# A change to a kernel

A Trainium2 kernel in raw Bass. Each change is traced through the code before it is run; then its result is given, and at the end why.

## The inputs

From the reference program:

~~~python
kernel_name = 'mk_seq_preln_d1_jaxref_r8_f7ae14'
_drawn_inputs = setup_inputs
def setup_inputs(seed: int=0):
    np.random.seed(seed)
    _w = jnp.asarray
    def _L0_attn_setup():
        import jax, jax.numpy as jnp
        import numpy as np
        DIM = 128
        HEADS = 16
        NEG = 10000000000.0
        def split_heads(v, heads):
            b, s, d = v.shape
            hd = d // heads
            v = v.reshape(b, s, hd, heads)
            return jnp.transpose(v, (0, 3, 1, 2))
        def merge_heads(v):
            b, h, s, hd = v.shape
            v = jnp.transpose(v, (0, 2, 3, 1))
            return v.reshape(b, s, h * hd)
        key = jax.random.key(seed)
        kx, kq, kk, kv, ko = jax.random.split(key, 5)
        x = jax.random.normal(kx, (2, 256, DIM), dtype=jnp.float32)
        qw = 0.05 * jax.random.normal(kq, (DIM, DIM), dtype=jnp.float32)
        kw = 0.05 * jax.random.normal(kk, (DIM, DIM), dtype=jnp.float32)
        vw = 0.05 * jax.random.normal(kv, (DIM, DIM), dtype=jnp.float32)
        ow = 0.05 * jax.random.normal(ko, (DIM, DIM), dtype=jnp.float32)
        return {'x': x, 'qw': qw, 'kw': kw, 'vw': vw, 'ow': ow}
    _L0_attn_in = _L0_attn_setup()
    def _L0_ffn_setup():
        import jax, jax.numpy as jnp
        import numpy as np
        D_MODEL, D_FF, N_EXPERTS, TOP_K = (128, 512, 8, 2)
        B, S = (2, 256)
        key = jax.random.key(seed)
        ks = jax.random.split(key, 7)
        scale = 0.02
        return {'x': jax.random.normal(ks[0], (B, S, D_MODEL), dtype=jnp.float32), 'W1': jax.random.normal(ks[1], (N_EXPERTS, D_MODEL, D_FF), dtype=jnp.float32) * scale, 'b1': jnp.zeros((N_EXPERTS, D_FF), dtype=jnp.float32), 'W2': jax.random.normal(ks[2], (N_EXPERTS, D_FF, D_MODEL), dtype=jnp.float32) * scale, 'b2': jnp.zeros((N_EXPERTS, D_MODEL), dtype=jnp.float32), 'Wg': jax.random.normal(ks[3], (D_MODEL, N_EXPERTS), dtype=jnp.float32) * scale, 'bg': jnp.zeros((N_EXPERTS,), dtype=jnp.float32)}
    _L0_ffn_in = _L0_ffn_setup()
    _d = {'L0_attn_x': _L0_attn_in['x'], 'L0_attn_qw': _L0_attn_in['qw'], 'L0_attn_kw': _L0_attn_in['kw'], 'L0_attn_vw': _L0_attn_in['vw'], 'L0_attn_ow': _L0_attn_in['ow'], 'L0_ffn_W1': _L0_ffn_in['W1'], 'L0_ffn_b1': _L0_ffn_in['b1'], 'L0_ffn_W2': _L0_ffn_in['W2'], 'L0_ffn_b2': _L0_ffn_in['b2'], 'L0_ffn_Wg': _L0_ffn_in['Wg'], 'L0_ffn_bg': _L0_ffn_in['bg']}
    _x0 = _d['L0_attn_x']
    _d['L0_attn_x'] = jax.random.normal(jax.random.fold_in(jax.random.key(seed), 1), (4, 512, 128), dtype=_x0.dtype)
    del _x0
    return _d
def setup_inputs(seed=0):
    import zlib
    import numpy as np
    out = dict(_drawn_inputs(seed))
    spreads = {'L0_ffn_b1': (0.0, 0.461), 'L0_ffn_b2': (0.0, 0.1), 'L0_ffn_bg': (0.0, 0.1)}
    factors = {'L0_attn_qw': 8.0, 'L0_attn_kw': 8.0}
    for name, (base, spread) in spreads.items():
        noise = np.random.default_rng([zlib.crc32(name.encode()), seed]).standard_normal(out[name].shape)
        drawn = base * np.exp(spread * noise) if base else spread * noise
        out[name] = jnp.asarray(drawn.astype(out[name].dtype))
    for name, factor in factors.items():
        out[name] = (out[name] * factor).astype(out[name].dtype)
    return out
~~~

## The kernel

This version passes the check below. Parts that the changes do not touch are left out, as marked.

~~~python
import math
from contextlib import ExitStack
import concourse.bass as bass
from concourse import mybir
F32 = mybir.dt.float32
F32R = mybir.dt.float32r
BF16 = mybir.dt.bfloat16
ALU = mybir.AluOpType
ACT = mybir.ActivationFunctionType
AX_X = mybir.AxisListType.X
P = 128
BATCHES, SEQ = 4, 512
TILES = SEQ // P
HEADS, HD = 16, 8
R = 4
GROUPS = HEADS // R
STEPS = BATCHES * GROUPS
EXPERTS, FF = 8, 512
FT = FF // P
SCALE = float(P) ** -0.5
EPS = 1e-5
MASKED = -1e30
LAG = 3
UNITS = BATCHES * FT
LAST_PAIR = EXPERTS // 2 - 1
PT_WIDTH = [SEQ - P * j for j in range(TILES)]
PT_AT = [R * sum(PT_WIDTH[:j]) for j in range(TILES)]
PT_SIZE = R * sum(PT_WIDTH)
SHIFTED = [(j, (r,)) for j in (0, 1) for r in range(R)] + [(j, pair) for j in (2, 3) for pair in ((0, 1), (2, 3))]
NSH = len(SHIFTED)
LAST_UNIT = {3: 0, 7: 1, 9: 2, 11: 3}
RING = 3
SCORES = [(r, tiles) for r in range(R) for tiles in ((0, 1), (2,), (3,))]
NSC = len(SCORES)
SCORES_BEFORE = [sum(len(tiles) for _, tiles in SCORES[:i]) for i in range(NSC + 1)]
NMAX = SCORES_BEFORE[NSC]
AHEAD = 0
PV_SLOT = {0: 0, 2: 1, 4: 2, 6: 3}
CHOICES = 13
FIRST_STEP = -4
def batch_at(n, offset):
    b, rest = divmod(n - offset, GROUPS)
    return b if rest == 0 and 0 <= b < BATCHES else None
# ... lines 44 to 46 left out
    def per_batch(name, offset, *parts):
        b = batch_at(n, offset)
        if b is not None:
            events.extend((name, b, i) for i in parts or (None,))
# ... lines 51 to 64 left out
                per_batch(name, offset, *parts)
    return events
PER_BATCH = [
    ("ln1_stats", -4, 0, 0), ("ln1_stats", -4, 1, 1), ("ln1_stats", -4, 2, 2), ("ln1_stats", -4, 3, 3),
    ("ln1_stats", -4, 4, 4), ("ln1_normalise", -4, 4), ("x_transpose", -4, 10),
    ("q_project", -3, 0), ("k_project", -3, 3), ("v_project", 0, 7),
    ("attn_transpose", 5, 8), ("project", 5, 10),
    ("ln2_stats", 5, 11, 0, 1), ("ln2_stats", 6, 0, 2, 3), ("ln2_stats", 6, 1, 4), ("ln2_normalise", 6, 1),
    ("x2_transpose", 6, 6), ("gate", 6, 9), ("choose", 6, 10, 0, 1), ("choose", 6, 11, 2, 3),
    ("choose", 7, 0, 4, 5), ("choose", 7, 1, 6, 7), ("choose", 7, 2, 8, 9), ("choose", 7, 3, 10, 11),
    ("choose", 7, 4, 12), ("gap_power", 7, 4), ("share", 7, 6, 0, 1), ("share", 7, 7, 2, 3), ("share", 7, 8, 4),
    ("weight_transpose", 7, 10),
]
B3, S15 = BATCHES - 1, STEPS - 1
TAIL = {
    -3: [("pv", S15, 0)], -2: [("pv", S15, 1)], -1: [("out_transpose", S15 - 1, None), ("pv", S15, 2)],
    0: [("pv", S15, 3)], 1: [("out_transpose", S15, None)], 2: [("attn_transpose", B3, None)],
    3: [("project", B3, None)] + [("ln2_stats", B3, i) for i in range(5)] + [("ln2_normalise", B3, None)],
    5: [("x2_transpose", B3, None)],
    7: [("gate", B3, None)] + [("choose", B3, i) for i in range(6)],
    8: [("choose", B3, i) for i in range(6, CHOICES)] + [("gap_power", B3, None)],
# ... lines 86 to 88 left out
MAIN = [e for n in range(FIRST_STEP, STEPS) for e in plan(n)]
PLAN = MAIN + [e for l in sorted(TAIL) for e in TAIL[l]]
SHARED = ("max_transpose", "q_project", "k_project", "x2_transpose", "out_transpose", "attn_transpose",
          "gate", "weight_transpose", "v_project", "project", "x_transpose")
LN_USE = {(e[0][:3], e[1]): i + 1 for i, e in enumerate([e for e in PLAN if e[0].endswith("_normalise")])}
SHARED_USE = {(e[0], e[1]): i for i, e in enumerate([e for e in PLAN if e[0] in SHARED])}
def peeled(pair, which):
    return isinstance(pair, int) and pair == which
def build(nc, x, qw, kw, vw, ow, W1, b1, W2, b2, Wg, bg, out):
    with ExitStack() as ctx:
        def sb(name, shape, dt=F32):
            return ctx.enter_context(nc.sbuf_tensor(name, shape, dt))
        def sem(name):
            return ctx.enter_context(nc.semaphore(name))
        q_planes = nc.dram_tensor("q_planes", (2, HEADS, 3, HD, SEQ), F32, kind="Internal").ap()
        k_planes = nc.dram_tensor("k_planes", (2, HEADS, 3, HD, SEQ), F32, kind="Internal").ap()
        weight_rows = nc.dram_tensor("weight_rows", (BATCHES, EXPERTS, SEQ), F32, kind="Internal").ap()
        ident = sb("ident", [P, P])
        causal = sb("causal", [P, SEQ])
        minus_half = sb("minus_half", [P, TILES])
# ... lines 109 to 113 left out
        xs = sb("xs", [P, BATCHES, TILES, P])
        stats = sb("stats", [P, TILES, 6])
        moments = sb("moments", [P, TILES, 2])
        var_eps = sb("var_eps", [P, TILES])
        rstd = sb("rstd", [P, TILES])
        xn = sb("xn", [P, TILES, P])
        xn_t = sb("xn_t", [P, SEQ])
        qk_f = sb("qk_f", [P, 2, SEQ])
        q_hi, q_lo, k_hi, k_lo = (sb(n, [P, SEQ], F32R) for n in ("q_hi", "q_lo", "k_hi", "k_lo"))
        q_stack = sb("q_stack", [P, GROUPS, R, SEQ], F32R)
        k_stack = sb("k_stack", [P, GROUPS, SEQ], F32R)
        v_ones = sb("v_ones", [P, TILES, HEADS, 32])
        row_max = sb("row_max", [P, 2, R * TILES])
        neg_max = sb("neg_max", [R * TILES, 2, P], F32R)
# ... lines 128 to 133 left out
        x2n = sb("x2n", [P, TILES, P])
# ... lines 135 to 153 left out
        banks = ctx.enter_context(nc.psum_tensor("banks", [P, 8, SEQ], F32))
        ps_scores, ps_shifted = banks[:, 0:RING], banks[:, RING:2 * RING]
        ps_pv, ps_shared = banks[:, 6], banks[:, 7]
        ps_y, ps_h, ps_final = banks[:, 0:2], banks[:, 2:2 + FT], banks[:, 6:8]
        x0_loaded, x_loaded = sem("x0_loaded"), sem("x_loaded")
        w_loaded = sem("w_loaded")
        ident_ready, causal_ready, k_stack_set = sem("ident_ready"), sem("causal_ready"), sem("k_stack_set")
        stacks_cleared, v_cleared = sem("stacks_cleared"), sem("v_cleared")
        dve_chain, pool_chain = sem("dve_chain"), sem("pool_chain")
        var_ready, normalised = sem("var_ready"), sem("normalised")
        q_hi_ready, k_hi_ready = sem("q_hi_ready"), sem("k_hi_ready")
        planes_written = sem("planes_written")
        stack_loaded = [sem("stack_loaded_even"), sem("stack_loaded_odd")]
        max_loaded = [sem("max_loaded_even"), sem("max_loaded_odd")]
        scores_ready, max_done = sem("scores_ready"), sem("max_done")
        shared_filled, shared_drained = sem("shared_filled"), sem("shared_drained")
# ... lines 170 to 185 left out
        filled = lambda stage, n: SHARED_USE[stage, n] + 1
# ... lines 187 to 193 left out
        def _(sp):
            sp.dma_start(xs[:, 0], x_tiles[:, 0]).then_inc(x0_loaded, 16)
            for dst, src in ((qw_s, qw), (kw_s, kw), (vw_s, vw), (ow_s, ow), (wg_s, Wg)):
                sp.dma_start(dst[:, :], src).then_inc(w_loaded, 16)
            sp.dma_start(bg_s[:, :], bg.rearrange("(a e) -> a e", a=1).to_broadcast([P, EXPERTS])).then_inc(w_loaded, 16)
            def load_expert(k):
                e, slot = expert_of(k), k % 2
                if k >= 2:
                    sp.wait_ge(acc_done, 1 + BATCHES * (k - 1))
                sp.dma_start(w1_in[:, slot], W1[e]).then_inc(w12_loaded[slot], 16)
                sp.dma_start(w2_in[:, slot], W2[e].rearrange("(f p) d -> p f d", p=P)).then_inc(w12_loaded[slot], 16)
            def load_bias(k):
                e, slot = expert_of(k), k % 2
                sp.dma_start(b1_s[:, slot], b1[e]).then_inc(bias_loaded[slot], 16)
                sp.dma_start(b2_s[:, slot:slot + 1], b2[e]).then_inc(bias_loaded[slot], 16)
            def load_routing(k, batches):
                e, slot = expert_of(k), k % 2
                src = weight_rows[:, e]
                dst = weight_bc[:, slot].rearrange("p (b t) -> p b t", b=BATCHES)
                for b in batches:
                    sp.dma_start(dst[:, b], src[b:b + 1].to_broadcast([P, SEQ])).then_inc(routing_loaded[slot], 16)
            def load_stacks(n):
                b, g = divmod(n, GROUPS)
                if n < GROUPS:
                    sp.wait_ge(stacks_cleared, n + 1)
                    sp.wait_ge(k_stack_set, 1)
                if g == 0:
                    sp.wait_ge(planes_written, 16 * 6 * (b + 1))
                if n >= GROUPS:
                    sp.wait_ge(shifted_ready, NSH * (n - GROUPS + 1))
                for r in range(R):
                    sp.dma_start(q_stack[32 * r:32 * r + 3 * HD, g, r].bitcast(F32),
                                 q_planes[b % 2][R * g + r].rearrange("c i t -> (c i) t"))\
                        .then_inc(stack_loaded[n % 2], 16)
                    sp.dma_start(k_stack[32 * r:32 * r + 3 * HD, g].bitcast(F32),
                                 k_planes[b % 2][R * g + r].rearrange("c i t -> (c i) t"))\
                        .then_inc(stack_loaded[n % 2], 16)
            for stage, n, i in PLAN:
                if stage == "max_transpose":
                    sp.wait_ge(shared_drained, drained(stage, n))
                    for r in range(R):
                        row = 32 * r + 3 * HD
                        sp.dma_start(q_stack[row:row + 1, n % GROUPS, r].bitcast(F32),
                                     neg_max[r * TILES:(r + 1) * TILES, n % 2].bitcast(F32))\
                            .then_inc(max_loaded[n % 2], 16)
                if stage == "k_project":
                    b, par = n, n % 2
                    if b >= 2:
                        sp.wait_ge(stack_loaded[0], 16 * 2 * R * 2 * (b - 1))
                        sp.wait_ge(stack_loaded[1], 16 * 2 * R * 2 * (b - 1))
                    sp.wait_ge(shared_drained, drained("q_project", b))
                    q_dst = q_planes[par].rearrange("h c i t -> c h (i t)")
                    k_dst = k_planes[par].rearrange("h c i t -> c h (i t)")
                    for dst, src in ((q_dst[0], q_hi), (q_dst[1], q_hi), (q_dst[2], q_lo)):
                        sp.dma_start(dst, src[:, :].bitcast(F32)).then_inc(planes_written, 16)
                    sp.wait_ge(shared_drained, drained("k_project", b))
                    for dst, src in ((k_dst[0], k_hi), (k_dst[1], k_lo), (k_dst[2], k_hi)):
                        sp.dma_start(dst, src[:, :].bitcast(F32)).then_inc(planes_written, 16)
                    if b == 0:
                        load_stacks(0)
                        sp.dma_start(xs[:, 1:], x_tiles[:, 1:]).then_inc(x_loaded, 16)
                if (stage, i) == ("scores", 5) and n + 1 < STEPS:
                    load_stacks(n + 1)
                    if n < 2:
                        load_expert(n)
                        load_bias(n)
                if stage == "weight_transpose":
                    if n == BATCHES - 1:
                        sp.wait_ge(weights_written, 16 * n)
                        sp.wait_ge(pv_done, STEPS)
                        load_routing(0, range(n))
                    sp.wait_ge(shared_drained, drained(stage, n))
# ... lines 266 to 275 left out
            for b in range(BATCHES):
                sp.wait_ge(out_ready, b + 1)
                sp.dma_start(out_tiles[:, b], xs[:, b]).then_inc(out_stored, 16)
            sp.wait_ge(out_stored, 16 * BATCHES)
        @block.tensor
        def _(pe):
            def shared(stage, n):
                if SHARED_USE[stage, n]:
                    pe.wait_ge(shared_drained, SHARED_USE[stage, n])
            def attention(stage, n, i):
                if stage == "scores":
                    r, tiles = SCORES[i]
                    unit = NSC * n + i
                    if i == 0:
                        pe.wait_ge(stack_loaded[n % 2], 16 * 2 * R * (n // 2 + 1))
                    if unit >= RING:
                        pe.wait_ge(max_done, maxima(unit - RING + 1))
                    for at, t in enumerate(tiles):
                        width = max(P * (t + 1), 2 * P)
                        last = nc.tensor.matmul(ps_scores[:, unit % RING, 2 * P * at:2 * P * at + width],
                                                q_stack[:, n % GROUPS, r, t * P:(t + 1) * P],
                                                k_stack[:, n % GROUPS, 0:width], start=True, stop=True,
                                                skip_group_check=True)
                    last.then_inc(scores_ready, 1)
                elif stage == "max_transpose":
                    shared(stage, n)
                    pe.wait_ge(max_done, NMAX * (n + 1))
                    nc.tensor.transpose(ps_shared[0:R * TILES, 0:P], row_max[:, n % 2], ident[:, :])\
                        .then_inc(shared_filled, 1)
                elif stage == "shifted":
                    j, heads = SHIFTED[i]
                    unit = NSH * n + i
                    if i == 0:
                        pe.wait_ge(max_loaded[n % 2], 16 * R * (n // 2 + 1))
                    if unit >= RING:
                        pe.wait_ge(exp_done, unit + 1 - RING)
                    q0 = min(P * j, SEQ - 2 * P)
                    for at, r in enumerate(heads):
                        col = at * (SEQ - q0)
                        last = nc.tensor.matmul(ps_shifted[:, unit % RING, col:col + SEQ - q0],
                                                k_stack[:, n % GROUPS, j * P:(j + 1) * P],
                                                q_stack[:, n % GROUPS, r, q0:SEQ], start=True, stop=True,
                                                skip_group_check=True)
                    last.then_inc(shifted_ready, 1)
                elif stage == "pv":
                    j = i
                    pe.wait_ge(causal_done, TILES * n + j + 1)
                    if j == 0:
                        pe.wait_ge(shared_drained, drained("v_project", n // GROUPS))
                        if n:
                            pe.wait_ge(pv_saved, n)
                    for r in range(R):
                        at = PT_AT[j] + r * PT_WIDTH[j]
# ... lines 329 to 332 left out
                    if j == TILES - 1:
                        last.then_inc(pv_done, 1)
                elif stage == "out_transpose":
                    shared(stage, n)
                    pe.wait_ge(pv_saved, n + 1)
                    for t in range(TILES):
                        last = nc.tensor.transpose(ps_shared[:, t * P:(t + 1) * P],
                                                   pv_s[:, n % 2, t * P:(t + 1) * P], ident[:, :])
                    last.then_inc(shared_filled, 1)
                elif stage in ("x_transpose", "attn_transpose", "x2_transpose"):
                    shared(stage, n)
                    src = {"x_transpose": xn, "attn_transpose": attn, "x2_transpose": x2n}[stage]
                    if stage == "attn_transpose":
                        pe.wait_ge(shared_drained, drained("out_transpose", GROUPS * (n + 1) - 1))
                    else:
                        pe.wait_ge(normalised, LN_USE["ln1" if stage == "x_transpose" else "ln2", n])
                    for t in range(TILES):
                        last = nc.tensor.transpose(ps_shared[:, t * P:(t + 1) * P], src[:, t], ident[:, :])
                    last.then_inc(shared_filled, 1)
                elif stage in ("q_project", "k_project"):
                    shared(stage, n)
                    if n == 0:
                        pe.wait_ge(w_loaded, 16 * 6)
                    w = qw_s if stage == "q_project" else kw_s
                    nc.tensor.matmul(ps_shared, w[:, :], xn_t[:, :], start=True, stop=True)\
                        .then_inc(shared_filled, 1)
                elif stage == "v_project":
                    shared(stage, n)
                    for t in range(TILES):
                        last = nc.tensor.matmul(ps_shared[:, t * P:(t + 1) * P], xn_t[:, t * P:(t + 1) * P],
                                                vw_s[:, :], start=True, stop=True, skip_group_check=True)
                    last.then_inc(shared_filled, 1)
                elif stage == "project":
                    shared(stage, n)
                    for t in range(TILES):
                        last = nc.tensor.matmul(ps_shared[:, t * P:(t + 1) * P], attn_t[:, t * P:(t + 1) * P],
                                                ow_s[:, :], start=True, stop=True, skip_group_check=True)
                    last.then_inc(shared_filled, 1)
                elif stage == "gate":
                    shared(stage, n)
                    for t in range(TILES):
                        last = nc.tensor.matmul(ps_shared[:, t * EXPERTS:(t + 1) * EXPERTS],
                                                x2n_t[:, t * P:(t + 1) * P], wg_s[:, :],
                                                start=True, stop=True, skip_group_check=True)
                    last.then_inc(shared_filled, 1)
                elif stage == "weight_transpose":
                    shared(stage, n)
                    pe.wait_ge(weights_ready, n + 1)
                    nc.tensor.transpose(ps_shared[0:EXPERTS * TILES, 0:P],
                                        weights[:, :, :].rearrange("p e t -> p (e t)"), ident[:, :])\
                        .then_inc(shared_filled, 1)
            def up(local, pair):
                unit = UNITS * 2 * pair + local
                k2, b, f = (local // UNITS) % 2, (local // FT) % BATCHES, local % FT
                if local % UNITS == 0:
                    pe.wait_ge(w12_split, 2 * pair + local // UNITS + 1)
                if peeled(pair, 0) and local < UNITS and f == 0:
                    pe.wait_ge(x2_split, b + 1)
                pe.wait_ge(act_done, 2 * unit + 2)
                cols = slice(f * P, (f + 1) * P)
                for i, (w, xx) in enumerate(((w1_hi, x_hi), (w1_hi, x_lo), (w1_lo, x_hi))):
                    last = nc.tensor.matmul(ps_h[:, f], w[:, k2, cols], xx[:, b], start=(i == 0), stop=(i == 2))
                last.then_inc(h_ready, 1)
            def down(local, pair):
                unit = UNITS * 2 * pair + local
                k2, b, f = local // UNITS, (local // FT) % BATCHES, local % FT
                pe.wait_ge(lo_done, unit + 1)
                if f == 0:
                    pe.wait_ge(y_free, 2 * BATCHES * pair + local // FT + 1)
                for i, (w, aa) in enumerate(((w2_hi, act_hi), (w2_hi, act_lo), (w2_lo, act_hi))):
                    last = nc.tensor.matmul(ps_y[:, (local // FT) % 2], w[:, k2, f], aa[:, f],
                                            start=(f == 0 and i == 0), stop=(f == FT - 1 and i == 2))
                last.then_inc(unit_done, 1)
# ... lines 406 to 425 left out
            for b in range(BATCHES):
                pe.wait_ge(acc_done, 1 + (EXPERTS - 1) * BATCHES + b + 1)
                if b >= 2:
                    pe.wait_ge(out_ready, b - 1)
                for t in range(TILES):
                    last = nc.tensor.transpose(ps_final[:, b % 2, t * P:(t + 1) * P],
                                               acc[:, b, t * P:(t + 1) * P], ident[:, :])
                last.then_inc(final_ready, 1)
        @block.scalar
        def _(act):
            def from_shared(stage, n, dst, src, signal=shared_drained, scale=1.0):
                act.wait_ge(shared_filled, filled(stage, n))
                nc.scalar.activation(dst, src, ACT.Copy, scale=scale).then_inc(signal, 1)
            def attention(stage, n, i):
                if stage == "max_transpose":
                    if n >= 2:
                        act.wait_ge(max_loaded[n % 2], 16 * R * (n // 2))
                    from_shared(stage, n, neg_max[:, n % 2], ps_shared[0:R * TILES, 0:P], scale=-1.0)
                elif stage == "shifted":
                    j, heads = SHIFTED[i]
                    unit = NSH * n + i
                    act.wait_ge(shifted_ready, unit + 1)
                    if i == 0 and n >= 2:
                        act.wait_ge(pv_done, n - 1)
                    width = PT_WIDTH[j]
                    at = PT_AT[j] + heads[0] * width
                    made = max(width, 2 * P)
                    src = ps_shifted[:, unit % RING, 0:len(heads) * made].rearrange(
                        "p (h q) -> p h q", q=made)[:, :, made - width:made]
                    nc.scalar.activation(
                        p_t[:, n % 2, at:at + len(heads) * width].rearrange("p (h q) -> p h q", q=width),
                        src, ACT.Exp, scale=SCALE).then_inc(exp_done, 1)
                elif stage == "pv" and i == TILES - 1:
                    act.wait_ge(pv_done, n + 1)
                    if n >= 2:
                        act.wait_ge(shared_filled, filled("out_transpose", n - 2))
                    nc.scalar.activation(pv_s[:, n % 2], ps_pv, ACT.Copy).then_inc(pv_saved, 1)
                elif stage == "x_transpose":
                    from_shared(stage, n, xn_t[:, :], ps_shared)
                elif stage == "q_project":
                    if n:
                        act.wait_ge(planes_written, 16 * 6 * n)
                    from_shared(stage, n, q_hi[:, :], ps_shared, q_hi_ready)
                elif stage == "k_project":
                    from_shared(stage, n, k_hi[:, :], ps_shared, k_hi_ready)
                elif stage == "v_project":
                    act.wait_ge(v_cleared, 2)
                    from_shared(stage, n, v_ones[:, :, :, 0:HD].rearrange("p t h i -> p t i h"),
                                ps_shared.rearrange("p (t i h) -> p t i h", t=TILES, i=HD))
                elif stage == "attn_transpose":
                    from_shared(stage, n, attn_t[:, :], ps_shared)
                elif stage == "x2_transpose":
                    if n:
                        act.wait_ge(x2_split, n)
                    from_shared(stage, n, x2n_t[:, :], ps_shared)
                elif stage == "weight_transpose":
                    if n:
                        act.wait_ge(weights_written, 16 * n)
                    from_shared(stage, n, weights_t[:, :], ps_shared[0:EXPERTS * TILES, 0:P])
            def activate(local, pair, func):
                unit = UNITS * 2 * pair + local
                slot, f = local // UNITS, local % FT
                if local % UNITS == 0:
                    act.wait_ge(bias_loaded[slot], 16 * 2 * (pair + 1))
                act.wait_ge(h_ready, unit + 1)
                act.wait_ge(unit_done, unit + 1)
                for dst in (act_f, act_hi):
                    nc.scalar.activation(dst[:, f], ps_h[:, f], func, bias=b1_s[:, slot, f:f + 1])\
                        .then_inc(act_done, 1)
# ... lines 495 to 505 left out
        @block.vector
        def _(dve):
            chain = [0]
            nc.vector.memset(k_stack[:, :, :].bitcast(F32), 1.0).then_inc(k_stack_set, 1)
            def mark(ins):
                chain[0] += 1
                ins.then_inc(dve_chain, 1)
            def written():
                dve.wait_ge(dve_chain, chain[0])
            per_expert = lambda s: s.unsqueeze(2).to_broadcast([P, TILES, EXPERTS])
            per_tile = lambda s: s[:, :].unsqueeze(1).to_broadcast([P, TILES, EXPERTS])
            def first_largest(step, values, top, chosen):
                written()
                if step == 0:
                    mark(nc.vector.tensor_reduce(top, values, AX_X, ALU.max))
                elif step == 1:
                    mark(nc.vector.tensor_tensor(equal, values, per_expert(top), ALU.is_equal))
                elif step == 2:
                    mark(nc.vector.tensor_tensor(ranked, equal, per_tile(rank), ALU.mult))
                elif step == 3:
                    mark(nc.vector.tensor_reduce(best, ranked, AX_X, ALU.max))
                elif step == 4:
                    mark(nc.vector.tensor_tensor(chosen, ranked, per_expert(best), ALU.is_equal))
            logits, equal, ranked, first, others, second, part_1, part_2 = (gate_f[:, i] for i in range(8))
            top_1, best, top_2, _, gap, gap_e, total, share_1, share_2 = (gate_s[:, i] for i in range(9))
            def attention(stage, n, i):
                if stage in ("ln1_stats", "ln2_stats"):
                    if i == 0:
                        if stage == "ln2_stats":
                            dve.wait_ge(shared_drained, drained("project", n))
                        else:
                            dve.wait_ge(x_loaded, 16) if n else dve.wait_ge(x0_loaded, 16)
                    if i < TILES:
                        mark(nc.vector.bn_stats(stats[:, i], xs[:, n, i]))
                    else:
                        use = LN_USE[stage[:3], n]
                        if use > 1:
                            dve.wait_ge(normalised, use - 1)
                        written()
                        for t in range(TILES):
                            last = nc.vector.bn_aggr(moments[:, t], stats[:, t])
                        mark(last)
                        written()
                        nc.vector.tensor_scalar(var_eps[:, :], moments[:, :, 1], EPS, None, ALU.add)\
                            .then_inc(var_ready, 1)
                elif stage == "scores":
                    r, tiles = SCORES[i]
                    unit = NSC * n + i
                    if i == 0:
                        dve.wait_ge(causal_ready, 1)
                        if n >= 2:
                            dve.wait_ge(shared_filled, filled("max_transpose", n - 2))
                    dve.wait_ge(scores_ready, unit + 1)
                    for at, t in enumerate(tiles):
                        count = maxima(unit) + at
                        if count >= 4:
                            dve.wait_ge(max_done, count - 3)
                        width = P * (t + 1)
                        col = r * TILES + t
# ... lines 565 to 569 left out
                elif stage in ("q_project", "k_project"):
                    hi, lo, ready = (q_hi, q_lo, q_hi_ready) if stage == "q_project" else (k_hi, k_lo, k_hi_ready)
                    dve.wait_ge(ready, n + 1)
                    nc.vector.tensor_tensor(lo[:, :], ps_shared, hi[:, :].bitcast(F32), ALU.subtract)\
                        .then_inc(shared_drained, 1)
# ... lines 575 to 630 left out
            def split_lo(local, pair):
                f = local % FT
                dve.wait_ge(act_done, 2 * (2 * UNITS * pair + local + 1) + 2 * FT)
                nc.vector.tensor_tensor(act_lo[:, f], act_f[:, f], act_hi[:, f].bitcast(F32), ALU.subtract)\
                    .then_inc(lo_done, 1)
# ... lines 636 to 651 left out
            def expert_unit(local, pair):
                if local + 1 < 2 * UNITS or not peeled(pair, LAST_PAIR):
                    split_lo(local + 1, pair)
                if local >= 0 and local % FT == FT - 1:
                    add_expert(local // FT, pair)
# ... lines 657 to 674 left out
        def _(pool):
            chain = [0]
            def link(ins):
                chain[0] += 1
                ins.then_inc(pool_chain, 1)
                pool.wait_ge(pool_chain, chain[0])
# ... lines 681 to 685 left out
            def clear_operands():
                link(nc.gpsimd.memset(causal[:, :], 0.0))
                tail = causal[:, SEQ - P:SEQ]
                nc.gpsimd.affine_select(out=tail, in_=tail, compare_op=ALU.is_ge, fill=MASKED, base=0,
                                        pattern=[[-1, P]], channel_multiplier=1).then_inc(causal_ready, 1)
                for g in range(1, GROUPS):
                    nc.gpsimd.memset(q_stack[:, g].bitcast(F32), 0.0).then_inc(stacks_cleared, 1)
                nc.gpsimd.memset(v_ones[:, :, :, :], 0.0).then_inc(v_cleared, 1)
                pool.wait_ge(v_cleared, 1)
                nc.gpsimd.memset(v_ones[:, :, :, HD:HD + 1], 1.0).then_inc(v_cleared, 1)
                nc.gpsimd.iota(rank[:, :], [[-1, EXPERTS]], base=EXPERTS, channel_multiplier=0,
                               allow_small_or_imprecise_dtypes=True)
                nc.gpsimd.memset(acc[:, :, :], 0.0).then_inc(acc_done, 1)
            def split(src, hi, lo, signal):
                link(nc.gpsimd.tensor_scalar(hi, src, 1.0, 1.0, ALU.mult, ALU.mult))
                ins = nc.gpsimd.tensor_tensor(lo, src, hi.bitcast(F32), ALU.subtract)
                if signal is not None:
                    ins.then_inc(signal, 1)
            def split_expert(k):
                slot = k % 2
                pool.wait_ge(w12_loaded[slot], 16 * 2 * (k // 2 + 1))
                split(w1_in[:, slot], w1_hi[:, slot], w1_lo[:, slot], None)
                flat = lambda w: w[:, slot].rearrange("p f d -> p (f d)")
                split(flat(w2_in), flat(w2_hi), flat(w2_lo), w12_split)
            nc.gpsimd.memset(q_stack[:, 0].bitcast(F32), 0.0).then_inc(stacks_cleared, 1)
            for stage, n, i in PLAN:
                if stage in ("ln1_normalise", "ln2_normalise"):
                    src, dst, transpose = xs[:, n], xn, "x_transpose"
                    if stage == "ln2_normalise":
                        dst, transpose = x2n, "x2_transpose"
                    pool.wait_ge(var_ready, LN_USE[stage[:3], n])
                    link(nc.gpsimd.tensor_tensor(rstd[:, :], var_eps[:, :], minus_half[:, :], ALU.pow))
                    if n:
                        pool.wait_ge(shared_filled, filled(transpose, n - 1))
                    for t in range(TILES):
                        last = nc.gpsimd.tensor_scalar(dst[:, t], src[:, t], moments[:, t, 0:1],
                                                       rstd[:, t:t + 1], ALU.subtract, ALU.mult)
                    last.then_inc(normalised, 1)
                    if (stage, n) == ("ln1_normalise", 0):
                        clear_operands()
                elif stage == "shifted":
                    j, heads = SHIFTED[i]
                    if i in LAST_UNIT:
                        pool.wait_ge(exp_done, NSH * n + i + 1)
                        diag = p_t[:, n % 2, PT_AT[j]:PT_AT[j] + R * PT_WIDTH[j]].rearrange(
                            "p (h q) -> p h q", h=R)[:, :, 0:P]
# ... lines 732 to 734 left out
                elif stage == "gap_power":
                    pool.wait_ge(gap_ready, n + 1)
                    nc.gpsimd.tensor_tensor(gate_s[:, 5], euler[:, :], gate_s[:, 4], ALU.pow).then_inc(gap_exp, 1)
                elif stage == "x2_transpose":
                    pool.wait_ge(shared_drained, drained(stage, n))
                    split(x2n_t[:, :], x_hi[:, n], x_lo[:, n], x2_split)
                    if n < 2:
# ... lines 742 to 744 left out
def kernel(L0_attn_x, L0_attn_qw, L0_attn_kw, L0_attn_vw, L0_attn_ow,
# ... lines 746 to 760 left out
    args = [nc.dram_tensor(name, a.shape, F32, kind="ExternalInput").ap() for name, a in arrays.items()]
    out = nc.dram_tensor("out", (BATCHES, SEQ, P), F32, kind="ExternalOutput").ap()
# ... lines 763 to 766 left out
~~~

## The check

Each version is built for the chip and then run in the instruction-level simulator with its race detector on. The run must end, and the outputs must be finite and agree with the reference within bounds. A version can fail by a data race, a semaphore race, a deadlock, NaN or inf, wrong values, a read of memory that it has not written, or a refusal by the build. The simulator fills memory that was never written with NaN and refuses most reads of bytes that still belong to an earlier tile.

## Change 1, to the kernel above

~~~diff
--- before.py
+++ after.py
@@ -37,7 +37,7 @@
 AHEAD = 0
 PV_SLOT = {0: 0, 2: 1, 4: 2, 6: 3}
 CHOICES = 13
-FIRST_STEP = -4
+FIRST_STEP = -5
 def batch_at(n, offset):
     b, rest = divmod(n - offset, GROUPS)
     return b if rest == 0 and 0 <= b < BATCHES else None
@@ -65,21 +65,25 @@
                 per_batch(name, offset, *parts)
     return events
 PER_BATCH = [
-    ("ln1_stats", -4, 0, 0), ("ln1_stats", -4, 1, 1), ("ln1_stats", -4, 2, 2), ("ln1_stats", -4, 3, 3),
-    ("ln1_stats", -4, 4, 4), ("ln1_normalise", -4, 4), ("x_transpose", -4, 10),
-    ("q_project", -3, 0), ("k_project", -3, 3), ("v_project", 0, 7),
-    ("attn_transpose", 5, 8), ("project", 5, 10),
-    ("ln2_stats", 5, 11, 0, 1), ("ln2_stats", 6, 0, 2, 3), ("ln2_stats", 6, 1, 4), ("ln2_normalise", 6, 1),
-    ("x2_transpose", 6, 6), ("gate", 6, 9), ("choose", 6, 10, 0, 1), ("choose", 6, 11, 2, 3),
-    ("choose", 7, 0, 4, 5), ("choose", 7, 1, 6, 7), ("choose", 7, 2, 8, 9), ("choose", 7, 3, 10, 11),
-    ("choose", 7, 4, 12), ("gap_power", 7, 4), ("share", 7, 6, 0, 1), ("share", 7, 7, 2, 3), ("share", 7, 8, 4),
-    ("weight_transpose", 7, 10),
+    ("ln1_stats", -5, 0, 0), ("ln1_stats", -5, 1, 1), ("ln1_stats", -5, 3, 2), ("ln1_stats", -5, 4, 3),
+    ("ln1_stats", -5, 5, 4), ("ln1_power", -5, 5), ("ln1_normalise", -5, 7, 0), ("ln1_normalise", -5, 8, 1),
+    ("ln1_normalise", -5, 9, 2), ("ln1_normalise", -5, 10, 3),
+    ("x_transpose", -4, 0), ("q_project", -4, 6), ("k_project", -4, 8), ("v_project", 0, 10),
+    ("attn_transpose", 5, 7), ("project", 5, 9),
+    ("ln2_stats", 5, 10, 0), ("ln2_stats", 5, 11, 1), ("ln2_stats", 6, 0, 2), ("ln2_stats", 6, 1, 3),
+    ("ln2_stats", 6, 2, 4), ("ln2_power", 6, 2), ("ln2_normalise", 6, 4, 0), ("ln2_normalise", 6, 5, 1),
+    ("ln2_normalise", 6, 6, 2), ("ln2_normalise", 6, 7, 3), ("x2_transpose", 6, 8), ("gate", 6, 11),
+    ("choose", 7, 0, 0, 1), ("choose", 7, 1, 2), ("choose", 7, 2, 3, 4), ("choose", 7, 3, 5, 6),
+    ("choose", 7, 4, 7), ("choose", 7, 5, 8, 9), ("choose", 7, 6, 10, 11), ("choose", 7, 7, 12),
+    ("gap_power", 7, 7), ("share", 7, 9, 0, 1), ("share", 7, 10, 2, 3), ("share", 7, 11, 4),
+    ("weight_transpose", 7, 11),
 ]
 B3, S15 = BATCHES - 1, STEPS - 1
 TAIL = {
     -3: [("pv", S15, 0)], -2: [("pv", S15, 1)], -1: [("out_transpose", S15 - 1, None), ("pv", S15, 2)],
     0: [("pv", S15, 3)], 1: [("out_transpose", S15, None)], 2: [("attn_transpose", B3, None)],
-    3: [("project", B3, None)] + [("ln2_stats", B3, i) for i in range(5)] + [("ln2_normalise", B3, None)],
+    3: [("project", B3, None)] + [("ln2_stats", B3, i) for i in range(5)]
+       + [("ln2_power", B3, None)] + [("ln2_normalise", B3, i) for i in range(TILES)],
     5: [("x2_transpose", B3, None)],
     7: [("gate", B3, None)] + [("choose", B3, i) for i in range(6)],
     8: [("choose", B3, i) for i in range(6, CHOICES)] + [("gap_power", B3, None)],
@@ -90,7 +94,7 @@
 PLAN = MAIN + [e for l in sorted(TAIL) for e in TAIL[l]]
 SHARED = ("max_transpose", "q_project", "k_project", "x2_transpose", "out_transpose", "attn_transpose",
           "gate", "weight_transpose", "v_project", "project", "x_transpose")
-LN_USE = {(e[0][:3], e[1]): i + 1 for i, e in enumerate([e for e in PLAN if e[0].endswith("_normalise")])}
+LN_USE = {(e[0][:3], e[1]): i + 1 for i, e in enumerate([e for e in PLAN if e[0].endswith("_power") and e[0] != "gap_power"])}
 SHARED_USE = {(e[0], e[1]): i for i, e in enumerate([e for e in PLAN if e[0] in SHARED])}
 def peeled(pair, which):
     return isinstance(pair, int) and pair == which
@@ -101,7 +105,7 @@
         def sem(name):
             return ctx.enter_context(nc.semaphore(name))
         q_planes = nc.dram_tensor("q_planes", (2, HEADS, 3, HD, SEQ), F32, kind="Internal").ap()
-        k_planes = nc.dram_tensor("k_planes", (2, HEADS, 3, HD, SEQ), F32, kind="Internal").ap()
+        k_planes = nc.dram_tensor("k_planes", (2, HEADS, 4, HD, SEQ), F32, kind="Internal").ap()
         weight_rows = nc.dram_tensor("weight_rows", (BATCHES, EXPERTS, SEQ), F32, kind="Internal").ap()
         ident = sb("ident", [P, P])
         causal = sb("causal", [P, SEQ])
@@ -117,7 +121,7 @@
         var_eps = sb("var_eps", [P, TILES])
         rstd = sb("rstd", [P, TILES])
         xn = sb("xn", [P, TILES, P])
-        xn_t = sb("xn_t", [P, SEQ])
+        xn_t = sb("xn_t", [P, 2, SEQ])
         qk_f = sb("qk_f", [P, 2, SEQ])
         q_hi, q_lo, k_hi, k_lo = (sb(n, [P, SEQ], F32R) for n in ("q_hi", "q_lo", "k_hi", "k_lo"))
         q_stack = sb("q_stack", [P, GROUPS, R, SEQ], F32R)
@@ -157,11 +161,12 @@
         ps_y, ps_h, ps_final = banks[:, 0:2], banks[:, 2:2 + FT], banks[:, 6:8]
         x0_loaded, x_loaded = sem("x0_loaded"), sem("x_loaded")
         w_loaded = sem("w_loaded")
-        ident_ready, causal_ready, k_stack_set = sem("ident_ready"), sem("causal_ready"), sem("k_stack_set")
+        ident_ready, causal_ready, ones_ready = sem("ident_ready"), sem("causal_ready"), sem("ones_ready")
         stacks_cleared, v_cleared = sem("stacks_cleared"), sem("v_cleared")
         dve_chain, pool_chain = sem("dve_chain"), sem("pool_chain")
-        var_ready, normalised = sem("var_ready"), sem("normalised")
+        var_ready, rstd_ready, normalised = sem("var_ready"), sem("rstd_ready"), sem("normalised")
         q_hi_ready, k_hi_ready = sem("q_hi_ready"), sem("k_hi_ready")
+        planes_set = sem("planes_set")
         planes_written = sem("planes_written")
         stack_loaded = [sem("stack_loaded_even"), sem("stack_loaded_odd")]
         max_loaded = [sem("max_loaded_even"), sem("max_loaded_odd")]
@@ -196,6 +201,10 @@
             for dst, src in ((qw_s, qw), (kw_s, kw), (vw_s, vw), (ow_s, ow), (wg_s, Wg)):
                 sp.dma_start(dst[:, :], src).then_inc(w_loaded, 16)
             sp.dma_start(bg_s[:, :], bg.rearrange("(a e) -> a e", a=1).to_broadcast([P, EXPERTS])).then_inc(w_loaded, 16)
+            sp.wait_ge(ones_ready, 1)
+            for par in range(2):
+                sp.dma_start(k_planes[par].rearrange("h c i t -> c h (i t)")[3],
+                             k_stack[:, GROUPS - 1].bitcast(F32)).then_inc(planes_set, 16)
             def load_expert(k):
                 e, slot = expert_of(k), k % 2
                 if k >= 2:
@@ -214,9 +223,11 @@
                     sp.dma_start(dst[:, b], src[b:b + 1].to_broadcast([P, SEQ])).then_inc(routing_loaded[slot], 16)
             def load_stacks(n):
                 b, g = divmod(n, GROUPS)
+                if n >= 2:
+                    sp.wait_ge(scores_ready, NSC * (n - 2) + 1)
                 if n < GROUPS:
                     sp.wait_ge(stacks_cleared, n + 1)
-                    sp.wait_ge(k_stack_set, 1)
+                    sp.wait_ge(planes_set, 16 * 2)
                 if g == 0:
                     sp.wait_ge(planes_written, 16 * 6 * (b + 1))
                 if n >= GROUPS:
@@ -225,22 +236,19 @@
                     sp.dma_start(q_stack[32 * r:32 * r + 3 * HD, g, r].bitcast(F32),
                                  q_planes[b % 2][R * g + r].rearrange("c i t -> (c i) t"))\
                         .then_inc(stack_loaded[n % 2], 16)
-                    sp.dma_start(k_stack[32 * r:32 * r + 3 * HD, g].bitcast(F32),
-                                 k_planes[b % 2][R * g + r].rearrange("c i t -> (c i) t"))\
-                        .then_inc(stack_loaded[n % 2], 16)
+                sp.dma_start(k_stack[:, g].bitcast(F32),
+                             k_planes[b % 2][R * g:R * g + R].rearrange("r c i t -> (r c i) t"))\
+                    .then_inc(stack_loaded[n % 2], 16)
             for stage, n, i in PLAN:
                 if stage == "max_transpose":
                     sp.wait_ge(shared_drained, drained(stage, n))
-                    for r in range(R):
-                        row = 32 * r + 3 * HD
-                        sp.dma_start(q_stack[row:row + 1, n % GROUPS, r].bitcast(F32),
-                                     neg_max[r * TILES:(r + 1) * TILES, n % 2].bitcast(F32))\
-                            .then_inc(max_loaded[n % 2], 16)
+                    sp.dma_start(q_stack[3 * HD:3 * HD + 1, n % GROUPS].bitcast(F32),
+                                 neg_max[:, n % 2].bitcast(F32)).then_inc(max_loaded[n % 2], 16)
                 if stage == "k_project":
                     b, par = n, n % 2
                     if b >= 2:
-                        sp.wait_ge(stack_loaded[0], 16 * 2 * R * 2 * (b - 1))
-                        sp.wait_ge(stack_loaded[1], 16 * 2 * R * 2 * (b - 1))
+                        sp.wait_ge(stack_loaded[0], 16 * (R + 1) * 2 * (b - 1))
+                        sp.wait_ge(stack_loaded[1], 16 * (R + 1) * 2 * (b - 1))
                     sp.wait_ge(shared_drained, drained("q_project", b))
                     q_dst = q_planes[par].rearrange("h c i t -> c h (i t)")
                     k_dst = k_planes[par].rearrange("h c i t -> c h (i t)")
@@ -252,7 +260,7 @@
                     if b == 0:
                         load_stacks(0)
                         sp.dma_start(xs[:, 1:], x_tiles[:, 1:]).then_inc(x_loaded, 16)
-                if (stage, i) == ("scores", 5) and n + 1 < STEPS:
+                if (stage, i) == ("scores", 0) and n + 1 < STEPS:
                     load_stacks(n + 1)
                     if n < 2:
                         load_expert(n)
@@ -287,7 +295,7 @@
                     r, tiles = SCORES[i]
                     unit = NSC * n + i
                     if i == 0:
-                        pe.wait_ge(stack_loaded[n % 2], 16 * 2 * R * (n // 2 + 1))
+                        pe.wait_ge(stack_loaded[n % 2], 16 * (R + 1) * (n // 2 + 1))
                     if unit >= RING:
                         pe.wait_ge(max_done, maxima(unit - RING + 1))
                     for at, t in enumerate(tiles):
@@ -306,7 +314,7 @@
                     j, heads = SHIFTED[i]
                     unit = NSH * n + i
                     if i == 0:
-                        pe.wait_ge(max_loaded[n % 2], 16 * R * (n // 2 + 1))
+                        pe.wait_ge(max_loaded[n % 2], 16 * (n // 2 + 1))
                     if unit >= RING:
                         pe.wait_ge(exp_done, unit + 1 - RING)
                     q0 = min(P * j, SEQ - 2 * P)
@@ -345,7 +353,7 @@
                     if stage == "attn_transpose":
                         pe.wait_ge(shared_drained, drained("out_transpose", GROUPS * (n + 1) - 1))
                     else:
-                        pe.wait_ge(normalised, LN_USE["ln1" if stage == "x_transpose" else "ln2", n])
+                        pe.wait_ge(normalised, TILES * LN_USE["ln1" if stage == "x_transpose" else "ln2", n])
                     for t in range(TILES):
                         last = nc.tensor.transpose(ps_shared[:, t * P:(t + 1) * P], src[:, t], ident[:, :])
                     last.then_inc(shared_filled, 1)
@@ -354,12 +362,12 @@
                     if n == 0:
                         pe.wait_ge(w_loaded, 16 * 6)
                     w = qw_s if stage == "q_project" else kw_s
-                    nc.tensor.matmul(ps_shared, w[:, :], xn_t[:, :], start=True, stop=True)\
+                    nc.tensor.matmul(ps_shared, w[:, :], xn_t[:, n % 2], start=True, stop=True)\
                         .then_inc(shared_filled, 1)
                 elif stage == "v_project":
                     shared(stage, n)
                     for t in range(TILES):
-                        last = nc.tensor.matmul(ps_shared[:, t * P:(t + 1) * P], xn_t[:, t * P:(t + 1) * P],
+                        last = nc.tensor.matmul(ps_shared[:, t * P:(t + 1) * P], xn_t[:, n % 2, t * P:(t + 1) * P],
                                                 vw_s[:, :], start=True, stop=True, skip_group_check=True)
                     last.then_inc(shared_filled, 1)
                 elif stage == "project":
@@ -439,7 +447,7 @@
             def attention(stage, n, i):
                 if stage == "max_transpose":
                     if n >= 2:
-                        act.wait_ge(max_loaded[n % 2], 16 * R * (n // 2))
+                        act.wait_ge(max_loaded[n % 2], 16 * (n // 2))
                     from_shared(stage, n, neg_max[:, n % 2], ps_shared[0:R * TILES, 0:P], scale=-1.0)
                 elif stage == "shifted":
                     j, heads = SHIFTED[i]
@@ -461,7 +469,7 @@
                         act.wait_ge(shared_filled, filled("out_transpose", n - 2))
                     nc.scalar.activation(pv_s[:, n % 2], ps_pv, ACT.Copy).then_inc(pv_saved, 1)
                 elif stage == "x_transpose":
-                    from_shared(stage, n, xn_t[:, :], ps_shared)
+                    from_shared(stage, n, xn_t[:, n % 2], ps_shared)
                 elif stage == "q_project":
                     if n:
                         act.wait_ge(planes_written, 16 * 6 * n)
@@ -506,7 +514,7 @@
         @block.vector
         def _(dve):
             chain = [0]
-            nc.vector.memset(k_stack[:, :, :].bitcast(F32), 1.0).then_inc(k_stack_set, 1)
+            nc.vector.memset(k_stack[:, GROUPS - 1].bitcast(F32), 1.0).then_inc(ones_ready, 1)
             def mark(ins):
                 chain[0] += 1
                 ins.then_inc(dve_chain, 1)
@@ -540,7 +548,7 @@
                     else:
                         use = LN_USE[stage[:3], n]
                         if use > 1:
-                            dve.wait_ge(normalised, use - 1)
+                            dve.wait_ge(normalised, TILES * (use - 1))
                         written()
                         for t in range(TILES):
                             last = nc.vector.bn_aggr(moments[:, t], stats[:, t])
@@ -548,6 +556,14 @@
                         written()
                         nc.vector.tensor_scalar(var_eps[:, :], moments[:, :, 1], EPS, None, ALU.add)\
                             .then_inc(var_ready, 1)
+                elif stage in ("ln1_normalise", "ln2_normalise"):
+                    dst, transpose = (xn, "x_transpose") if stage == "ln1_normalise" else (x2n, "x2_transpose")
+                    if i == 0:
+                        dve.wait_ge(rstd_ready, LN_USE[stage[:3], n])
+                        if n:
+                            dve.wait_ge(shared_filled, filled(transpose, n - 1))
+                    nc.vector.tensor_scalar(dst[:, i], xs[:, n, i], moments[:, i, 0:1], rstd[:, i:i + 1],
+                                            ALU.subtract, ALU.mult).then_inc(normalised, 1)
                 elif stage == "scores":
                     r, tiles = SCORES[i]
                     unit = NSC * n + i
@@ -709,19 +725,11 @@
                 split(flat(w2_in), flat(w2_hi), flat(w2_lo), w12_split)
             nc.gpsimd.memset(q_stack[:, 0].bitcast(F32), 0.0).then_inc(stacks_cleared, 1)
             for stage, n, i in PLAN:
-                if stage in ("ln1_normalise", "ln2_normalise"):
-                    src, dst, transpose = xs[:, n], xn, "x_transpose"
-                    if stage == "ln2_normalise":
-                        dst, transpose = x2n, "x2_transpose"
+                if stage in ("ln1_power", "ln2_power"):
                     pool.wait_ge(var_ready, LN_USE[stage[:3], n])
-                    link(nc.gpsimd.tensor_tensor(rstd[:, :], var_eps[:, :], minus_half[:, :], ALU.pow))
-                    if n:
-                        pool.wait_ge(shared_filled, filled(transpose, n - 1))
-                    for t in range(TILES):
-                        last = nc.gpsimd.tensor_scalar(dst[:, t], src[:, t], moments[:, t, 0:1],
-                                                       rstd[:, t:t + 1], ALU.subtract, ALU.mult)
-                    last.then_inc(normalised, 1)
-                    if (stage, n) == ("ln1_normalise", 0):
+                    nc.gpsimd.tensor_tensor(rstd[:, :], var_eps[:, :], minus_half[:, :], ALU.pow)\
+                        .then_inc(rstd_ready, 1)
+                    if (stage, n) == ("ln1_power", 0):
                         clear_operands()
                 elif stage == "shifted":
                     j, heads = SHIFTED[i]
~~~

### Trace

1. The hunks in order, without judgement.
   - `FIRST_STEP` goes from -4 to -5.
   - `PER_BATCH` and `TAIL` are rescheduled. The `_normalise` events become a `_power` event and four tile events.
   - `LN_USE` is keyed on `_power`.
   - `k_planes` gets four planes. `xn_t` gets two slots (+2 KiB per partition).
   - `k_stack_set` becomes `ones_ready`; `rstd_ready` and `planes_set` are new.
   - SP writes ones into plane 3 of both parities from `k_stack[:, 3]`.
   - `load_stacks` gets a `scores_ready` wait, and one 128-row k DMA replaces four.
   - One max DMA, to row 24, replaces four.
   - `stack_loaded` and `max_loaded` counts change. `load_stacks(n + 1)` moves from scores unit 5 to unit 0.
   - The `normalised` counts are multiplied by `TILES`. PE and ACT index `xn_t` by `n % 2`.
   - The DVE memset covers only `k_stack[:, 3]`.
   - Normalisation moves from Pool to DVE; Pool keeps the power.

2. Ones plane: who writes it before the first read? DVE runs `memset(k_stack[:, GROUPS - 1]...).then_inc(ones_ready, 1)`. SP waits for 1, then issues two DMAs of 128×512 = 65536 elements into 16×4096 = 65536, raising `planes_set` to 32. `load_stacks(0)` waits `planes_set, 16 * 2`, the full count of both. Slot 3 itself is overwritten only by `load_stacks(3)`, behind the same wait, so both source reads have finished. Element order does not matter for a constant.

3. k load. `k_planes[b % 2][R * g:R * g + R]` viewed as `(r c i) t` has 4·4·8 = 128 rows of 512. The strides are 16384, 4096 and 512, so the rows merge evenly. Row 32r + 8c + i receives plane c of head r, and rows 32r+24 to 32r+31 receive ones. All 128 partitions of each slot are written, so dropping the memset of slots 0 to 2 leaves no unwritten row for PE.

4. Max row: is it right for heads r > 0 to use row 24? Block `q_stack[:, g, r]` is zero outside rows 32r to 32r+23, by the Pool memset. Row 24 lies outside every loaded range (0–23, 32–55, 64–87, 96–119). Row 24 of `k_stack` is a ones row for the whole slot, so the product adds -max once for every head. The source is `neg_max` [16, 128] with row r·4+t; the destination is four blocks of 512 on one partition. Both hold 2048 elements in order r, t, q.

5. Is a stale maximum left in row 24 harmful at scores of step n+4? Those scores are shifted by the old row, per query, and the new row is minus the shifted maximum. In `shifted` the new row replaces the old one, leaving a constant per query (step 4: old row -m0, new row m0-m1, largest exponent m0). The `HD` column of `v_ones` holds 1.0, supplying a denominator with the same factor; the normalising lines are left out. The old layout had the same algebra, one row per head, so no new number arises. PE reads row 24 only after `max_loaded`.

6. Counts. `stack_loaded` gets R+1 = 5 DMAs per step, 80 per step and parity. PE waits 80 at n=0, 80 at n=1, 160 at n=2 and 640 at n=15. `max_loaded` gets 16: PE waits 16 at n=0 and 128 at n=15. ACT waits `16 * (n // 2)`, the DMA of n-2. All agree.

7. Can a later load meet an earlier wait? The Trainium skill's DMA page warns that two DMAs in flight on one semaphore can fill each other's count. `load_stacks(n)` now waits `scores_ready, NSC * (n - 2) + 1`: for n=2 that is 1, for n=15 it is 157. PE reaches that value only after its `stack_loaded` wait of step n-2. The five DMAs of one step are awaited by their sum. For max, DMA n follows `max_transpose(n)`, which ACT drains only after `max_loaded` of n-2.

8. SP at `k_project` b=2 waits 16·5·2·1 = 160 on both parities: loads 0, 2 and 1, 3. Could load 4 fill the count? Load 4 was issued after `scores_ready` reached NSC·2+1, so load 2 had landed; load 5 likewise implies load 3. The planes of parity 0 are therefore free.

9. Does the earlier load deadlock? `load_stacks(4)` needs `planes_written` 192. `k_project(1)` sits at offset -4, step 0 unit 8; the load is tied to `("scores", 3, 0)`, which lies later even if scores run one step ahead. The slot wait `NSH * (n - 3)` asks for shifted work of four steps before. Part of `plan` is left out, so the exact unit is not visible. `load_stacks(1)` waits `stacks_cleared, 2`, filled by `clear_operands` at `ln1_power(0)`.

10. `xn_t` slots. `x_transpose(b)` is at step 4b-4, `v_project(b)` at step 4b unit 10. `x_transpose(1)` at step 0 unit 0 writes slot 1 while slot 0 awaits `v_project(0)`. `x_transpose(2)` at step 4 reuses slot 0; ACT waits `filled`, which PE posts after `v_project(0)`. Matmuls complete in order, by the TensorE page of the Trainium skill. `v_ones` is rewritten after that same signal too, and PV_SLOT ends at unit 6, before unit 10.

11. LN order. ln1 of b occupies step 4b-5; ln2 occupies the end of step 4b+5 and step 4b+6 to unit 7. Modulo 4 these are 3, and 1 to 2, so the shared `moments`, `var_eps` and `rstd` never interleave. In unit 5, `ln1_stats` part 4 is listed before `ln1_power`, provided unseen `plan` keeps list order.

12. New DVE reads. `moments` is finished through `written()`, before `var_eps`; `rstd` through `dve.wait_ge(rstd_ready, LN_USE...)`. Each scalar is fp32 [P, 1] and all operands start at partition 0, which is legal. Use u+1 of `moments` waits `normalised` at 4u. Pool rewrites `rstd` only after the next `var_ready`, which follows that wait. DVE rewrites `var_eps` after having seen `rstd_ready` for the earlier use.

13. Removed Pool waits: the `shared_filled` guard on `xn`/`x2n` reappears in DVE at i=0, and the `link` after the power is replaced by `rstd_ready`. The next Pool instructions do not read `rstd`. `xs` for batch 1 is read at step -1; DVE waited `x_loaded`, issued at `k_project(0)` in step -4.

14. Late units: `choose` 12 precedes `gap_power` in unit 7; share 4 precedes `weight_transpose` in unit 11. `attn_transpose` at unit 7 needs `out_transpose(4b+3)` earlier; that line is left out, and TAIL places the `out_transpose` of the step before (`S15 - 1`) among the pv events, which end at unit 6. Space grows by 2 KiB; declarations are left out, so the total cannot be formed.

15. No fault is found. The riskiest new access is the 128-row k DMA into a live slot with a parity semaphore, closed by the `shifted_ready` wait and `sp.wait_ge(scores_ready, NSC * (n - 2) + 1)`. Unseen scheduling and space remain the only doubts. The forecast is a pass.

Verdict before the run: it passes the check (chance of passing: 84 in 100).

### Result

The version passed the check.

## Why change 1 passed

A near version failed with a semaphore race:

~~~text
SemaphoreRace: SP (I-92) increments semaphore 117:stack_loaded_even from 80 to 96 and is not ordered after PE (I-341)'s wait for it >= 80, which can be met by SP (I-73) (incremented it to 16), SP (I-74) (incremented it to 32), SP (I-75) (incremented it to 48), SP (I-76) (incremented it to 64), SP (I-77) (incremented it to 80) and also by SP (I-74) (incremented it to 32), SP (I-75) (incremented it to 48), SP (I-76) (incremented it to 64), SP (I-77) (incremented it to 80) and this update: on hardware the wait may pass after either.
~~~

From that version to this one:

~~~diff
--- before.py
+++ after.py
@@ -224,4 +224,6 @@
             def load_stacks(n):
                 b, g = divmod(n, GROUPS)
+                if n >= 2:
+                    sp.wait_ge(scores_ready, NSC * (n - 2) + 1)
                 if n < GROUPS:
                     sp.wait_ge(stacks_cleared, n + 1)
~~~

The easiest place to break is `stack_loaded[n % 2]`, one semaphore that every second step's loads share. The change issues `load_stacks(n + 1)` at `("scores", 0)` instead of `("scores", 5)`, and each step now posts five DMAs, 80 counts. Without a guard, load 2 can be in flight while PE has not passed its step 0 wait for 80.

The near version shows this. Its message has SP I-92 raising `stack_loaded_even` from 80 to 96, unordered with PE I-341's wait for 80; I-74 to I-77 plus I-92 could meet that wait without I-73. The rule is the message's, and the Trainium skill's DMA page gives the same hazard for DMAs in flight on one semaphore.

The only lines that differ are `if n >= 2:` and `sp.wait_ge(scores_ready, NSC * (n - 2) + 1)`. For load 2 the value is 1, which PE posts only from a matmul behind its step 0 wait. For load 15 it is 157, behind the wait of step 13.

The original kernel had no such line. Likely SP's wait on `shared_drained` for the earlier `max_transpose` stood before unit 5 and gave the order; `plan` is partly left out.

The trace in hindsight. The forecast was right, and step 7 decided it with the right line; its values 1 and 157 recount.

Step 2, "overwritten only by `load_stacks(3)`", is false: loads 7, 11 and 15 also write slot 3. Load 3 is merely the first, and SP issues the others after it.

Step 5, "PE reads row 24 only after `max_loaded`", is false: each scores matmul reads all 128 partitions of `q_stack` behind `stack_loaded`, so step 0 reads row 24 as zero before any maximum is loaded. SP's wait for the drained `max_transpose` orders that read before the overwrite.

Steps 9, 10, 11 and 14 lean on the left-out part of `plan`. The pass settles scheduling and space for the build and simulator; the chip was not run.

To carry over. When a load is issued earlier on a semaphore that alternate steps share, check that the issuer first waits, directly or through other engines' waits, on something the consumer posts after its previous wait on that semaphore, or for all the increments which that wait counts.
